# Order of the Pool engine's two tasks per pair in the involution loop: the low-part residue of the reduced features and the residual add

A Trainium2 kernel in raw Bass, reviewed for correctness before it was run.

## The reference

~~~python
import numpy as np
import jax
import jax.numpy as jnp
def _softmax(x, axis=-1):
    return jax.nn.softmax(x, axis=axis)
def _gelu(x):
    return jax.nn.gelu(x, approximate=True)
def _silu(x):
    return jax.nn.silu(x)
def _sigmoid(x):
    return jax.nn.sigmoid(x)
def _layernorm(x, axis=-1, eps=1e-05):
    m = jnp.mean(x, axis=axis, keepdims=True)
    v = jnp.var(x, axis=axis, keepdims=True)
    return (x - m) / jnp.sqrt(v + eps)
def _scatter_add(tgt, idx, src, axis=0):
    return tgt.at[idx].add(src)
def _segment_sum(src, seg, n):
    return jax.ops.segment_sum(src, seg, n)
kernel_name = 'mk_conv_preact_d2_conv_nhwc256_r4_504b0c'
def setup_inputs(seed: int=0):
    np.random.seed(seed)
    _w = jnp.asarray
    def _rec_inputs():
        import jax
        import jax.numpy as jnp
        _gk = jax.random.key(seed)
        x = 7.22e-05 + 1 * jax.random.normal(jax.random.fold_in(_gk, 1), (32, 32, 32, 64), jnp.float32)
        return x
    x = _rec_inputs()
    def _L0_conv_setup():
        import jax, jax.numpy as jnp
        import numpy as np
        K = 4
        STEPS = 3
        TOP_N = 2
        HEADS = 2
        DIM_HEAD = 16
        ROUTE_TEMP = 1.5
        C = 64
        def conv3x3(x, w, b):
            y = jax.lax.conv_general_dilated(x, w, window_strides=(1, 1), padding='SAME', dimension_numbers=('NHWC', 'HWIO', 'NHWC'))
            return y + b
        key = jax.random.key(seed)
        ks = jax.random.split(key, 8)
        B, H, W = (32, 32, 32)
        D = HEADS * DIM_HEAD
        glorot = jax.nn.initializers.glorot_uniform()
        x = jax.random.normal(ks[0], (B, H, W, C), dtype=jnp.float32)
        q = glorot(ks[1], (HEADS, DIM_HEAD), jnp.float32)
        Wk = glorot(ks[2], (C, D), jnp.float32)
        Wv = glorot(ks[3], (C, D), jnp.float32)
        Wmlp = glorot(ks[4], (D, K), jnp.float32)
        alpha = jnp.zeros((), jnp.float32)
        We = glorot(ks[5], (K * 3, 3, C, C), jnp.float32).reshape(K, 3, 3, C, C)
        be = jnp.zeros((K, C), jnp.float32)
        return {'x': x, 'q': q, 'Wk': Wk, 'Wv': Wv, 'Wmlp': Wmlp, 'alpha': alpha, 'We': We, 'be': be}
    _L0_conv_all = _L0_conv_setup()
    _L0_conv_in = {k: v for k, v in _L0_conv_all.items() if k in ('q', 'Wk', 'Wv', 'Wmlp', 'alpha', 'We', 'be')}
    del _L0_conv_all
    def _L1_conv_setup():
        import jax, jax.numpy as jnp
        import numpy as np
        F = 64
        K = 3
        G = 16
        RR = 4
        BN_EPS = 0.001
        key = jax.random.key(seed)
        ks = jax.random.split(key, 8)
        C = 64
        Cr = F // RR
        KKG = K * K * G
        s = lambda k, sh, fan: jax.random.normal(k, sh, jnp.float32) * (1.0 / np.sqrt(fan))
        return {'x': jax.random.normal(ks[0], (4, 32, 32, C), jnp.float32), 'Wr': s(ks[1], (C, Cr), C), 'br': jnp.zeros((Cr,), jnp.float32), 'gamma': jnp.ones((Cr,), jnp.float32), 'beta': jnp.zeros((Cr,), jnp.float32), 'mean': jax.random.normal(ks[2], (Cr,), jnp.float32) * 0.1, 'var': jax.random.uniform(ks[3], (Cr,), jnp.float32, 0.5, 1.5), 'Ws': s(ks[4], (Cr, KKG), Cr), 'bs': jnp.zeros((KKG,), jnp.float32), 'Wi': s(ks[5], (C, F), C), 'bi': jnp.zeros((F,), jnp.float32)}
    _L1_conv_all = _L1_conv_setup()
    _L1_conv_in = {k: v for k, v in _L1_conv_all.items() if k in ('Wr', 'br', 'gamma', 'beta', 'mean', 'var', 'Ws', 'bs', 'Wi', 'bi')}
    del _L1_conv_all
    return {'x': x, 'L0_conv_q': _L0_conv_in['q'], 'L0_conv_Wk': _L0_conv_in['Wk'], 'L0_conv_Wv': _L0_conv_in['Wv'], 'L0_conv_Wmlp': _L0_conv_in['Wmlp'], 'L0_conv_alpha': _L0_conv_in['alpha'], 'L0_conv_We': _L0_conv_in['We'], 'L0_conv_be': _L0_conv_in['be'], 'L1_conv_Wr': _L1_conv_in['Wr'], 'L1_conv_br': _L1_conv_in['br'], 'L1_conv_gamma': _L1_conv_in['gamma'], 'L1_conv_beta': _L1_conv_in['beta'], 'L1_conv_mean': _L1_conv_in['mean'], 'L1_conv_var': _L1_conv_in['var'], 'L1_conv_Ws': _L1_conv_in['Ws'], 'L1_conv_bs': _L1_conv_in['bs'], 'L1_conv_Wi': _L1_conv_in['Wi'], 'L1_conv_bi': _L1_conv_in['bi']}
def reference(x, L0_conv_q, L0_conv_Wk, L0_conv_Wv, L0_conv_Wmlp, L0_conv_alpha, L0_conv_We, L0_conv_be, L1_conv_Wr, L1_conv_br, L1_conv_gamma, L1_conv_beta, L1_conv_mean, L1_conv_var, L1_conv_Ws, L1_conv_bs, L1_conv_Wi, L1_conv_bi):
    import jax
    import jax.numpy as jnp
    def _L0_conv_ref(x, q, Wk, Wv, Wmlp, alpha, We, be):
        import jax, jax.numpy as jnp
        import numpy as np
        K = 4
        STEPS = 3
        TOP_N = 2
        HEADS = 2
        DIM_HEAD = 16
        ROUTE_TEMP = 1.5
        C = 64
        def conv3x3(x, w, b):
            y = jax.lax.conv_general_dilated(x, w, window_strides=(1, 1), padding='SAME', dimension_numbers=('NHWC', 'HWIO', 'NHWC'))
            return y + b
        B, H, W, Cc = x.shape
        S = H * W
        allowed = jnp.ones((B, K), x.dtype)
        last_oh = jax.nn.one_hot(jnp.full((B,), K - 1), K, dtype=x.dtype)
        scale = jnp.asarray(S, x.dtype)
        a = jax.nn.softplus(alpha)
        for t in range(STEPS):
            k = jnp.einsum('bhwc,cd->bhwd', x, Wk).reshape(B, S, HEADS, DIM_HEAD)
            v = jnp.einsum('bhwc,cd->bhwd', x, Wv).reshape(B, S, HEADS, DIM_HEAD)
            attn = jax.nn.softmax(jnp.einsum('nd,bsnd->bns', q, k) / jnp.sqrt(jnp.asarray(DIM_HEAD, x.dtype)), axis=-1)
            pooled = jnp.einsum('bns,bsnd->bnd', attn, v).reshape(B, HEADS * DIM_HEAD)
            logits = pooled @ Wmlp
            attn_map = attn.mean(axis=1).reshape(B, H, W, 1)
            masked_logits = jnp.where(allowed > 0.5, logits, jnp.asarray(-1000000000.0, x.dtype))
            weights = jax.nn.softmax(masked_logits / ROUTE_TEMP, axis=-1)
            top_vals, top_idx = jax.lax.top_k(weights, TOP_N)
            mask_oh = jax.nn.one_hot(top_idx, K, dtype=x.dtype).sum(axis=1)
            wm = weights * mask_oh
            wsel = wm / (wm.sum(axis=-1, keepdims=True) + 1e-09)
            x_mod = x * (1.0 + attn_map * scale * a)
            y = jnp.zeros_like(x)
            for e in range(K):
                ye = conv3x3(x_mod, We[e], be[e])
                y = y + wsel[:, e][:, None, None, None] * ye
            top1 = top_idx[:, 0]
            not_last = (top1 != K - 1).astype(x.dtype)
            delta = jax.nn.one_hot(top1, K, dtype=x.dtype) * not_last[:, None]
            allowed = jnp.clip(allowed - delta, 0.0, 1.0)
            allowed = jnp.maximum(allowed, last_oh)
            x = y
        return x
    def _L1_conv_ref(x, Wr, br, gamma, beta, mean, var, Ws, bs, Wi, bi):
        import jax, jax.numpy as jnp
        import numpy as np
        F = 64
        K = 3
        G = 16
        RR = 4
        BN_EPS = 0.001
        B, H, W, _ = x.shape
        KK = K * K
        r = jnp.einsum('bhwc,cd->bhwd', x, Wr) + br
        r = jax.nn.relu((r - mean) * jax.lax.rsqrt(var + BN_EPS) * gamma + beta)
        w = jnp.einsum('bhwd,dk->bhwk', r, Ws) + bs
        w = w.reshape(B, H, W, G, KK)[:, :, :, :, None, :]
        xi = jnp.einsum('bhwc,cf->bhwf', x, Wi) + bi
        pad = (K - 1) // 2
        xp = jnp.pad(xi, ((0, 0), (pad, pad), (pad, pad), (0, 0)))
        patches = jnp.stack([xp[:, i:i + H, j:j + W, :] for i in range(K) for j in range(K)], axis=3)
        patches = patches.reshape(B, H, W, G, F // G, KK)
        out = jnp.sum(w * patches, axis=-1)
        return out.reshape(B, H, W, F)
    def _gn(v, G=32, eps=1e-05):
        B_, H_, W_, C_ = v.shape
        g = v.reshape(B_, H_, W_, G, C_ // G)
        m = jnp.mean(g, axis=(1, 2, 4), keepdims=True)
        s = jnp.var(g, axis=(1, 2, 4), keepdims=True)
        return ((g - m) / jnp.sqrt(s + eps)).reshape(v.shape)
    def _ln_c(v, eps=1e-06):
        m = jnp.mean(v, axis=-1, keepdims=True)
        s = jnp.var(v, axis=-1, keepdims=True)
        return (v - m) / jnp.sqrt(s + eps)
    def _ln_t(v, eps=1e-05):
        m = jnp.mean(v, axis=-1, keepdims=True)
        s = jnp.var(v, axis=-1, keepdims=True)
        return (v - m) / jnp.sqrt(s + eps)
    def _to_tokens(v):
        B_, H_, W_, C_ = v.shape
        return v.reshape(B_, H_ * W_, C_)
    def _from_tokens(t, like):
        return t.reshape(like.shape)
    x = x + _L0_conv_ref(_gn(x), L0_conv_q, L0_conv_Wk, L0_conv_Wv, L0_conv_Wmlp, L0_conv_alpha, L0_conv_We, L0_conv_be)
    x = x + _L1_conv_ref(_gn(x), L1_conv_Wr, L1_conv_br, L1_conv_gamma, L1_conv_beta, L1_conv_mean, L1_conv_var, L1_conv_Ws, L1_conv_bs, L1_conv_Wi, L1_conv_bi)
    return x
_drawn_inputs = setup_inputs
def setup_inputs(seed=0):
    import zlib
    import numpy as np
    out = dict(_drawn_inputs(seed))
    spreads = {'L0_conv_be': (0.0, 0.1),
     'L1_conv_br': (0.0, 0.1),
     'L1_conv_gamma': (1.0, 0.2),
     'L1_conv_beta': (0.0, 0.1),
     'L1_conv_bs': (0.0, 0.1),
     'L1_conv_bi': (0.0, 0.1)}
    factors = {}
    for name, (base, spread) in spreads.items():
        noise = np.random.default_rng([zlib.crc32(name.encode()), seed]).standard_normal(out[name].shape)
        drawn = base * np.exp(spread * noise) if base else spread * noise
        out[name] = jnp.asarray(drawn.astype(out[name].dtype))
    for name, factor in factors.items():
        out[name] = (out[name] * factor).astype(out[name].dtype)
    return out
~~~

## The kernel before

This version passed the check below.

Parts that the change does not touch are left out, as marked.

~~~python
from contextlib import ExitStack
import numpy as np
import concourse.bass as bass
from concourse import mybir
F32 = mybir.dt.float32
F32R = mybir.dt.float32r
BF16 = mybir.dt.bfloat16
ALU = mybir.AluOpType
ACT = mybir.ActivationFunctionType
AX = mybir.AxisListType
B, H, W, C = 32, 32, 32, 64
S = H * W
NP = B // 2
GP = NP // 2
QP = GP // 2
HW = S // 2
PW = W + 2
PS = PW * PW
K = 4
HEADS, DH = 2, 16
D = HEADS * DH
STEPS = 3
PHASES = 2 * STEPS
QUADS = PHASES * QP
LAST = PHASES - 2
TEMP = 1.5
TAPS = 9
CR = 16
G16 = 16
GN_EPS = 1e-5
BN_EPS = 1e-3
PARTS = 3
AR = 96
RR = 98
TWO = 64
T = S // 128
CH = 4
# ... lines 38 to 55 left out
ATT_USES = att_uses()
SHORT = tuple(QP * p + j for p in range(1, PHASES) for j in (0, 2))
SHORT_FINAL = tuple(q for q in SHORT if q >= QP * LAST)
FINAL_PARTS = 2 * 2 * (2 * QP - len(SHORT_FINAL))
SPARE = 3
ROW = 3 * C
ROW_AT = (1, 0, 2)
# ... lines 63 to 77 left out
ROUTE_STEPS, LATE_STEPS = 20, 5
POW_STEP, WQ_STEP, GATE_STEP = 3, 9, 15
WSEL_STEP = 17
ZEROS = 4
CUT = H // 2 + 1
SMALL = (4 + K) * D + 29 + K
TOP = 2
GATHER_FROM = QP + 2
FORM_BLOCKS = 7
FORMS_WRITTEN = 3
EARLY = GP + 5
FIRST = (0, 2, 4, 6, 1, 3, 5, 7)
def chunk(c):
    return slice(c, GP, 2) if c < 2 else slice(CH * c, CH * c + CH)
ORDER = (0, 5, 1, 6, 2, 7, 3, 8, 4)
ROUNDS = ((0, 1), (2, 3), (4, 5), (6, 7), (8,))
ROUND_OF = [r for r, made in enumerate(ROUNDS) for _ in made]
PARTS_OF_SUM = 3
def build(nc, A, out):
    ctx = ExitStack()
    with ctx:
        def sb(name, shape, dt=F32):
            return ctx.enter_context(nc.sbuf_tensor(name, shape, dt))
        def sem(name):
            return ctx.enter_context(nc.semaphore(name))
# ... lines 103 to 147 left out
        forms = nc.dram_tensor("forms", (K, C, FORM_BLOCKS * ROW), F32, kind="Internal")
# ... lines 149 to 173 left out
        conv = ctx.enter_context(nc.psum_tensor("conv", [128, 2, S], F32))
        att = ctx.enter_context(nc.psum_tensor("att", [128, 2, S], F32))
# ... lines 176 to 313 left out
        CONSTS = [
# ... lines 315 to 318 left out
        LATE_CONSTS = [(st_sum, A["c_sum"]), (st_ws[AR:RR, :], A["bs"].partition_broadcast(2))]
        LATE_CONSTS += [(st_ws[CR * a:CR * a + CR, :], A["Ws"]) for a in range(2 * PARTS)]
        BLOCKS = [(wi[64 * n:64 * n + 64, 64 * n:64 * n + 64], A["Wi"]) for n in range(2)]
        BLOCKS += [(wr[64 * n:64 * n + 64, 32 * a + CR * n:32 * a + CR * n + CR], A["Wr"])
                   for n in range(2) for a in range(2)]
        CONSTS_IN = 16 * (len(CONSTS) + len(BLOCKS))
# ... lines 325 to 400 left out
        def _(eng):
# ... lines 402 to 511 left out
            def project(k, s, m):
                if not (isinstance(m, int) and m == 0):
                    eng.wait_ge(misc_free, m)
                eng.wait_ge(xn_ready, k + 1)
# ... lines 516 to 679 left out
            def expand(k, s, i):
# ... lines 681 to 685 left out
                for h, cols in halves():
                    if not (isinstance(k, int) and k == 0 and i < 2):
                        eng.wait_ge(prod_ready, 2 * (e - 2) + h + 1)
                    nc.tensor.matmul(conv[:, unit, cols], wse[:, ORDER[i], :], rstk[s][0:RR, cols],
# ... lines 690 to 705 left out
            def involve(k, s, first=False, last=False):
# ... lines 707 to 710 left out
                expand(k, s, 1)
                if not last:
                    project(k + 1, 1 - s, m)
                expand(k, s, 2)
                if not first:
                    add_up(k - 1, 3)
                    add_up(k - 1, 4)
                for i in (3, 4, 5):
                    expand(k, s, i)
                if not last:
                    project_xi(k + 1, 1 - s, m + 1)
                add_up(k, 0)
                expand(k, s, 6)
                expand(k, s, 7)
                if not first:
                    turn_back(k - 1, m if last else m + 2)
                expand(k, s, 8)
# ... lines 728 to 749 left out
        def _(eng):
# ... lines 751 to 896 left out
            for p in range(1, PHASES):
                for j in range(QP):
# ... lines 899 to 909 left out
                    if p < PHASES - 1 and j == 3:
                        round_attention(p + 1, 1)
                        round_attention(p + 1, 2)
                    if p < LAST and q not in SHORT:
                        for h in range(2):
                            empty_conv(q, h)
# ... lines 916 to 934 left out
            def empty_r(k, s, m):
                eng.wait_ge(misc_full, m + 1)
                if not (isinstance(k, int) and k == 0):
                    eng.wait_ge(rstk_ready, k)
                for h, cols in halves():
# ... lines 940 to 950 left out
            def empty_pix(k, s, m):
                eng.wait_ge(misc_full, m + 1)
                if not (isinstance(k, int) and k < 2):
                    eng.wait_ge(stored[s], (k - s) * 16)
                nc.scalar.activation(pix[s], att[:, 1, :].rearrange("p (t c) -> p t c", t=T), ACT.Copy)\
                    .then_inc(misc_free, 1)
            def involve(k, s, first=False, last=False):
                m = 2 if first else 3 * k + 2
                if not last:
                    empty_r(k + 1, 1 - s, m)
                if not first:
                    empty_sum(k - 1)
                if not last:
                    empty_xi(1 - s, m + 1)
                if not (isinstance(k, int) and k >= NP - 2):
                    normalise2(k + 2, s)
                if not first:
                    empty_pix(k - 1, 1 - s, m if last else m + 2)
            normalise2(0, 0)
# ... lines 970 to 991 left out
        def _(eng):
# ... lines 993 to 1345 left out
            combine(4)
            modulate(4)
            sum_rows(4)
            permuted(1)
            subtract_rows(4)
            pick_experts(1)
            for p in range(1, PHASES):
                for j in range(QP):
                    q = QP * p + j
                    attended = p < PHASES - 1
                    if q == QUADS - 1:
                        use = Use("gn", 4)
                        group_norm(att[:, use.unit, 0:2 * GP], slice(0, GP), GP, (att_full[use.unit], use.full), (att_free[use.unit], use.freed))
                        eng.wait_ge(late_lo, 2)
                        hi_of = wse[:, :, :].rearrange("p a b -> p (a b)")
                        v.scalar_tensor_tensor(hi_of, hi_of.bitcast(F32), masks[:, 3:4], st_bd.rearrange("p t c -> p (t c)"),
                                               ALU.mult, ALU.add).then_inc(wse_ready, 1)
                    if q - 1 in SHORT:
                        finish_rows(q - 1, 1)
                    elif q - 1 >= QP * LAST:
                        final(q - 1, 1)
                    if j == 3 and attended:
                        reduce_attention(p + 1, 0)
                    if q - 1 in SHORT_FINAL:
                        add_residual(q - 1)
                    if q + 1 < QUADS:
                        if j == 1 and attended:
                            read_logits(p + 1)
                            shift_logits(p + 1)
                        (combine_two if q + 1 >= GATHER_FROM else combine)(q + 1)
                        if j == 0 and attended:
                            row_max(p + 1)
                            weigh(p + 1)
                        if q in SHORT:
                            middle_rows(q)
                        if j == 3 and attended:
                            reduce_attention(p + 1, 1)
                            permuted(p + 1)
                        if q >= QP * LAST and q not in SHORT and j == 3:
                            final(q, 0)
                        modulate(q + 1)
                        if q in SHORT:
                            finish_rows(q, 0)
                        elif q >= QP * LAST and j < 3:
                            final(q, 0)
                        if q + 1 in SHORT:
                            sum_rows(q + 1)
                            subtract_rows(q + 1)
                    if q == QUADS - 1:
                        final(q, 0)
                        final_stats(q - 1)
            final(QUADS - 1, 1)
            eng.wait_ge(final_emptied, FINAL_PARTS)
            def product(k, s, i, first):
                e = k * TAPS + i
                unit = (s * TAPS + i) % 2
                kh, kw = divmod(ORDER[i], 3)
                if i == 0:
                    eng.wait_ge(misc_free, 2 if first else 3 * k + 1)
                if not first:
                    eng.wait_ge(sum_done, (k - 1) * len(ROUNDS) + ROUND_OF[i] + 1)
                for h in range(2):
                    rows = slice(16 * h, 16 * h + 16)
                    eng.wait_ge(exp_full, 2 * e + h + 1)
                    v.tensor_tensor(img(prod[i])[:, rows, :], img(conv[:, unit, :])[:, rows, :],
                                    xip[s][:, kh + 16 * h:kh + 16 * h + 16, kw:kw + W], ALU.mult).then_inc(prod_ready, 1)
            def involve(k, s, first=False):
                for i in range(TAPS):
                    product(k, s, i, first)
                    if first and i in (1, 3):
                        channel_stats(slot(QUADS - 1, i // 2))
            involve(0, 0, first=True)
            group_norm(att[:, 1, 0:2 * GP], slice(GP, NP), GP, (misc_full, 5), (misc_free, 5))
            with eng.Fori(0, GP - 1) as i:
                involve(2 * i + 1, 1)
                involve(2 * i + 2, 0)
            involve(NP - 1, 1)
            eng.wait_ge(sum_done, len(ROUNDS) * NP)
            eng.wait_ge(fin_ready, NP - 1)
            eng.wait_ge(misc_free, 3 * NP)
            for n in range(2):
                rows, bank = sum_of(n, 0)
                v.tensor_tensor(fin[own[n], 0:HW], att[rows, 0, bank], xin[own[n], NP - 1, 0:HW], ALU.add).then_inc(last_added, 1)
            for n in range(2):
                eng.wait_ge(last_copied, n + 1)
                v.tensor_tensor(fin[own[n], HW:S], fin[own[n], HW:S], xin[own[n], NP - 1, HW:S], ALU.add).then_inc(last_added, 1)
            eng.wait_ge(last_turned, 2)
            eng.wait_ge(stored[1], (NP - 2) * 16)
            v.tensor_copy(pix[1][:, T // 2:T, :], att[:, 1, HW:S].rearrange("p (t c) -> p t c", t=T // 2)).then_inc(last_emptied[1], 1)
        @block.gpsimd
        def _(eng):
            v = nc.gpsimd
            v.memset(minus_one[:, :], -1.0).then_inc(pool_step, 1)
            v.memset(mhalf[:, :], -0.5).then_inc(setup_pool, 1)
            v.memset(xpad[:, :, :, :], 0.0).then_inc(pads_in, 1)
            eng.wait_ge(pads_in, 1)
            eng.wait_ge(setup_pool, 1)
            def inverse_root(c, pairs, n):
                eng.wait_ge(variance_ready, c + 1)
                v.tensor_tensor(rstd[:, pairs], variance[:, pairs], mhalf[:, 0:n], ALU.pow)\
                    .then_inc(inverse_ready, 1)
                eng.wait_ge(inverse_ready, c + 1)
                v.tensor_tensor(nmr[:, pairs], negmean[:, pairs], rstd[:, pairs], ALU.mult)\
                    .then_inc(nmr_ready, 1)
            for c in range(2):
                inverse_root(c, chunk(c), CH)
            eng.wait_ge(setup, POW_STEP)
            eng.wait_ge(nmr_ready, 2)
            v.tensor_tensor(rsc[:, 2:3], rsc[:, 0:1], mhalf[:, 0:1], ALU.pow).then_inc(setup_pool, 1)
            eng.wait_ge(setup_pool, 2)
            inverse_root(2, chunk(2), CH)
            inverse_root(3, chunk(3), CH)
            eng.wait_ge(nmr_ready, 4)
            def row_forms():
                middle, upper, lower, plus = (experts[:, :, n * ROW:(n + 1) * ROW] for n in range(4))
                eng.wait_ge(consts_in, CONSTS_IN)
                v.tensor_tensor(plus, upper, lower, ALU.add).then_inc(forms_ready, 1)
                eng.wait_ge(forms_ready, 1)
                v.tensor_tensor(plus, plus, middle, ALU.add).then_inc(forms_ready, 1)
                eng.wait_ge(forms_ready, 2)
                v.tensor_scalar(plus, plus, 0.5, None, ALU.mult).then_inc(forms_ready, 1)
                eng.wait_ge(forms_ready, 3)
                eng.wait_ge(shift_full, 1)
                v.tensor_tensor(minus_forms[:, :, :], plus, middle, ALU.subtract).then_inc(forms_ready, 1)
            def bc(ap, axis, shape):
                return ap.unsqueeze(axis).to_broadcast(shape)
            ps = Steps(eng, pool_step)
            ps.start(1)
            eng.wait_ge(pool_step, 1)
            def fold(to, source, op):
                ps.then(v.tensor_tensor(rt[:, 6, :, 0:2], source[:, :, 0:2], source[:, :, 2:4], op))
                return to, rt[:, 6, :, 0], rt[:, 6, :, 1], op
            def route_beside(p):
                sh = [128, GP, K]
                ps.start(ps.base + ps.n)
                eng.wait_ge(rexp_ready, p + 1)
                ps.then(v.tensor_tensor(*fold(rs[:, 1, :], rt[:, 3, :, :], ALU.add)))
                w = rt[:, 4, :, :]
                ps.then(v.tensor_tensor(rs[:, 2, :], rs[:, 1, :], minus_one[:, :], ALU.pow))
                ps.then(v.tensor_tensor(w, rt[:, 3, :, :], bc(rs[:, 2, :], 2, sh), ALU.mult))
                full = [128, GP, K, K]
                wj, we = bc(w, 2, full), bc(w, 3, full)
                ps.then(v.tensor_tensor(cmp[:, 2, :, :, :], wj, we, ALU.subtract))
                ps.then(v.tensor_scalar(cmp[:, 0, :, :, :], cmp[:, 2, :, :, :], 0.0, None, ALU.is_gt))
                ps.then(v.tensor_scalar(cmp[:, 1, :, :, :], cmp[:, 2, :, :, :], 0.0, None, ALU.is_equal))
                ps.then(v.tensor_tensor(cmp[:, 2, :, :, :], cmp[:, 1, :, :, :], bc(earlier[:, :, :], 1, full), ALU.mult))
                ps.then(v.tensor_tensor(cmp[:, 1, :, :, :], cmp[:, 2, :, :, :], cmp[:, 0, :, :, :], ALU.add))
                ps.then(v.tensor_tensor(cmp[:, 0, :, :, 0:2], cmp[:, 1, :, :, 0:2], cmp[:, 1, :, :, 2:4], ALU.add))
                ps.then(v.tensor_tensor(rt[:, 5, :, :], cmp[:, 0, :, :, 0], cmp[:, 0, :, :, 1], ALU.add))
                ranked = [128, GP, TOP, K]
                own_rank, taken, half = cmp[:, 1, :, 0:TOP, :], cmp[:, 2, :, 0:TOP, :], cmp[:, 0, :, 0:TOP, 0:2]
                v.tensor_scalar(own_rank[:, :, 0, :], rt[:, 5, :, :], 0.5, None, ALU.is_lt)
                ps.then(v.tensor_scalar(own_rank[:, :, 1, :], rt[:, 5, :, :], 1.0, None, ALU.is_equal))
                ps.then(v.tensor_tensor(taken, own_rank, ramp.unsqueeze(1).unsqueeze(1).to_broadcast(ranked), ALU.mult))
                ps.then(v.tensor_tensor(half, taken[:, :, :, 0:2], taken[:, :, :, 2:4], ALU.add))
                ps.then(v.tensor_tensor(cmp[:, 0, :, 0:TOP, 2], half[:, :, :, 0], half[:, :, :, 1], ALU.add))
                v.tensor_copy(top_at[:, p % 2, :, :], cmp[:, 0, :, 0:TOP, 2]).then_inc(top_ready, 1)
                ps.then(v.tensor_scalar(rt[:, 6, :, :], rt[:, 5, :, :], 1.5, None, ALU.is_lt))
                ps.then(v.tensor_tensor(rt[:, 7, :, :], w, rt[:, 6, :, :], ALU.mult))
                ps.then(v.tensor_tensor(*fold(rs[:, 3, :], rt[:, 7, :, :], ALU.add)))
                ps.then(v.tensor_scalar(rs[:, 4, :], rs[:, 3, :], 1e-9, None, ALU.add))
                ps.then(v.tensor_tensor(rs[:, 5, :], rs[:, 4, :], minus_one[:, :], ALU.pow))
                v.tensor_tensor(wsel[:, p % 2, :, :], rt[:, 7, :, :], bc(rs[:, 5, :], 2, sh), ALU.mult).then_inc(wsel_ready, 1)
                eng.wait_ge(wsel_ready, p - 1)
                ps.then(v.tensor_tensor(taken, own_rank, bc(wsel[:, p % 2, :, :], 2, ranked), ALU.mult))
                eng.wait_ge(top_ready, p)
                ps.then(v.tensor_tensor(half, taken[:, :, :, 0:2], taken[:, :, :, 2:4], ALU.add))
                v.tensor_tensor(top_weight[:, p % 2, :, :], half[:, :, :, 0], half[:, :, :, 1], ALU.add).then_inc(top_weighed, 1)
                ps.then(v.tensor_scalar(rt[:, 0, :, :], rt[:, 5, :, :], 0.5, None, ALU.is_lt))
                ps.then(v.tensor_tensor(rt[:, 1, :, 0:K - 1], allowed[:, p % 2, :, 0:K - 1], rt[:, 0, :, 0:K - 1], ALU.subtract))
                ps.then(v.tensor_scalar(pack[:, p % 2, :, 1:K], rt[:, 1, :, 0:K - 1], 0.0, 1.0, ALU.max, ALU.min))
                ps.then(v.tensor_tensor(rt[:, 2, :, :], wsel[:, p % 2, :, :], bc(be_s[:, :], 1, sh), ALU.mult))
                v.tensor_tensor(*fold(pack[:, p % 2, :, 0], rt[:, 2, :, :], ALU.add)).then_inc(pack_ready, 1)
            row_forms()
            for p in range(2, PHASES):
                route_beside(p)
            eng.wait_ge(late_setup, LATE_STEPS - 1)
            bd = st_bd.rearrange("p t c -> p (t c)")
            v.tensor_tensor(bd, bd, wse[:, :, :].rearrange("p a b -> p (a b)").bitcast(F32), ALU.subtract).then_inc(late_lo, 1)
            eng.wait_ge(late_lo, 1)
            v.tensor_scalar(bd, bd, masks[:, 2:3], None, ALU.mult).then_inc(late_lo, 1)
            modulated(eng, QUADS - 1)
            for n in range(2):
                v.memset(xip[n], 0.0).then_inc(pads_zeroed, 1)
                eng.wait_ge(pads_zeroed, 2 * n + 1)
                v.memset(rstk[n][AR:RR, :].bitcast(F32), 1.0).then_inc(pads_zeroed, 1)
                eng.wait_ge(pads_zeroed, 2 * n + 2)
            inverse_root(4, slice(0, GP), GP)
            def r_lo(k, s):
                if isinstance(k, int) and k == 0:
                    eng.wait_ge(nmr_ready, 5)
                eng.wait_ge(rhi_ready, k + 1)
                v.tensor_tensor(rstk[s][32:64, :], r64[32:64, :], rstk[s][32:64, :].bitcast(F32), ALU.subtract)\
                    .then_inc(rstk_ready, 1)
                eng.wait_ge(rstk_ready, k + 1)
            def finish(k):
                eng.wait_ge(sum_emptied, PARTS_OF_SUM * (k + 1))
                v.tensor_tensor(fin, fin, xin[:, k, :], ALU.add).then_inc(fin_ready, 1)
                eng.wait_ge(fin_ready, k + 1)
            def involve(k, s, first=False, last=False):
                if not first:
                    finish(k - 1)
                if not last:
                    r_lo(k + 1, 1 - s)
            eng.wait_ge(late_lo, 2)
            r_lo(0, 0)
            involve(0, 0, first=True)
            inverse_root(5, slice(GP, NP), GP)
            with eng.Fori(0, GP - 1) as i:
                involve(2 * i + 1, 1)
                involve(2 * i + 2, 0)
            involve(NP - 1, 1, last=True)
def constants():
    row = np.arange(128)
    group, n, m, k = row // 32, row // 16 % 2, row // 8 % 2, row % 4
    pair = 2 * group + n
    heads_of = ((pair % QP)[:, None, None] == np.arange(QP)[:, None]) & (m[:, None, None] == np.arange(2))
    heads_of &= (k < PARTS)[:, None, None]
    ch = np.arange(128)
    total = np.zeros((2, C, TAPS + 1, 32), np.float32)
    for t in range(TAPS):
        for c in range(C):
            upper, o = divmod((t * C + c) // TAPS, 32)
            total[:, c, t + upper if t == TAPS // 2 else t + (t > TAPS // 2), o] = 1
    row = np.arange(RR)
    low = ((row >= 64) & (row < 96)) | (row == 97)
    masks = np.stack([(row % 32 < CR) | (row >= AR), (row % 32 >= CR) | (row >= AR), low, ~low], 1).astype(np.float32)
    return {
        "c_map": np.repeat(heads_of[..., None], C, 3).reshape(128, -1).astype(np.uint16) * np.uint16(BF16_ONE),
        "c_ident": np.eye(128, dtype=np.float32),
        "c_wide": np.concatenate([
            np.where(ch[:, None] // 2 == ch // 2, 0.5, 0), m[:, None] == ch // 64,
            np.repeat((heads_of & (k == 0)[:, None, None])[:, 0, :, None], C, 2).reshape(128, -1)], 1).astype(np.float32),
        "c_sum": total.reshape(2 * C, -1),
        "c_masks": masks,
    }
def small_constants(a):
    row = np.arange(128)
    pair, k = 2 * (row // 32) + row // 16 % 2, row % 4
    pick = (pair[:, None, None] == np.arange(GP)[:, None]) & (k[:, None, None] == np.arange(K))
    below = np.stack([-((k == 1) | (k == 2)).astype(np.float32), -(k == 2).astype(np.float32)], 1)
    def both(v):
        return np.tile(v, (2, 1))
    def all_rows(v):
        return np.tile(v.reshape(1, -1), (128, 1))
    rpar = np.stack([a["L1_conv_" + n] for n in ("br", "gamma", "beta", "mean", "var")], 1)
    return np.ascontiguousarray(np.concatenate([
        both(a["L0_conv_Wk"]), both(a["L0_conv_Wv"]), all_rows(a["L0_conv_q"]), all_rows(a["L0_conv_Wmlp"]),
        pick.reshape(128, -1), both(a["L0_conv_be"].T), all_rows(np.tril(np.ones((K, K)), -1)),
        np.tile(rpar, (128 // CR, 1)), below, all_rows(a["L0_conv_alpha"]), both(a["L1_conv_bi"].reshape(C, 1)),
        all_rows(np.arange(K)),
    ], 1).astype(np.float32))
def kernel(**inputs):
    import concourse.bacc as bacc
    from concourse.bass_utils import run_bass_kernel_spmd
    a = {n: np.ascontiguousarray(v) for n, v in inputs.items()}
    arrays = {
        "x": a["x"].reshape(B, S, C),
        "We": np.tile(np.ascontiguousarray(a["L0_conv_We"].reshape(K, 3, 3, C, C)[:, [1, 0, 2]].reshape(K * TAPS, C, C).transpose(1, 0, 2)).reshape(C, -1), (2, 1)),
        "c_small": small_constants(a),
        "Wr": a["L1_conv_Wr"], "Ws": a["L1_conv_Ws"], "bs": a["L1_conv_bs"], "Wi": a["L1_conv_Wi"],
        **constants(),
    }
    nc = bacc.Bacc("TRN2", target_bir_lowering=False, num_devices=1)
    A = {n: nc.dram_tensor("in_" + n, v.shape, mybir.dt.from_np(v.dtype), kind="ExternalInput").ap()
         for n, v in arrays.items()}
    out = nc.dram_tensor("out", (B, S, C), F32, kind="ExternalOutput").ap()
    build(nc, A, out)
    r = run_bass_kernel_spmd(nc, [{"in_" + n: v for n, v in arrays.items()}], core_ids=[0])
    return r.results[0]["out"].reshape(B, H, W, C)
~~~

## The change

In each trip of the last layer's loop, Pool makes the low half of the next pair's split reduced features (`r_lo`) and adds the residual to the previous pair's sum (`finish`). The change issues `r_lo(k + 1, 1 - s)` first. This matches ScalarE, which empties the next pair's features before the previous pair's sum. The next pair's expansion operand is then ready earlier, without waiting for `sum_emptied`.

~~~diff
--- before.py
+++ after.py
@@ -1542,12 +1542,12 @@
                 eng.wait_ge(sum_emptied, PARTS_OF_SUM * (k + 1))
                 v.tensor_tensor(fin, fin, xin[:, k, :], ALU.add).then_inc(fin_ready, 1)
                 eng.wait_ge(fin_ready, k + 1)
             def involve(k, s, first=False, last=False):
+                if not last:
+                    r_lo(k + 1, 1 - s)
                 if not first:
                     finish(k - 1)
-                if not last:
-                    r_lo(k + 1, 1 - s)
             eng.wait_ge(late_lo, 2)
             r_lo(0, 0)
             involve(0, 0, first=True)
             inverse_root(5, slice(GP, NP), GP)
~~~

## The check

The check is the build for the chip, then a run in the instruction-level simulator with its race detector on. The run must end, and the outputs must be finite and agree with the reference within bounds. The ways it can end:

A. it passes
B. a data race: two accesses to the same memory (SBUF, PSUM or DRAM) that nothing orders, a PSUM bank conflict among them
C. a semaphore race: a wait that different increments can meet, or an increment or clear that is not ordered with a wait and can change what the wait sees
D. deadlock or hang: instructions wait on each other for ever, whether the build finds the cycle, the simulator stops, or the run times out
E. NaN or inf turns up in an output or on the way
F. wrong values: finite, but they differ from the reference by more than the check allows
G. a read of memory that was never written or still holds another tile's data, or an access out of bounds
H. the build refuses the kernel: no space, an operand or instruction that the hardware rules do not allow, or a check of the builder such as low-precision accumulation
I. the chip stops the program with an error

## The review, before the run

Only trips with both tasks change, k = 1 to 14, all inside `Fori(0, GP - 1)`. `involve(0, first=True)` still runs only `r_lo(1, 1)`, and `involve(15, last=True)` only `finish(14)`. Operands, counts and wait values stay the same. What remains is whether the new order closes a cycle, or whether something relied on `finish(k-1)` preceding `r_lo(k+1)`.

**Deadlock (first risk).**
- `r_lo(k+1)` waits `rhi_ready >= k+2`, raised by ScalarE's `empty_r(k+1)`. That is the first item of ScalarE's trip k, ahead of `empty_sum(k-1)`.
- `empty_r(k+1)` needs `rstk_ready >= k+1`, which is `r_lo(k)` from Pool's previous trip. It also needs `misc_full >= 3k+3`, which comes from `project(k+1)`.
- TensorE issues `project(k+1)` after `expand(k,s,1)` and before `add_up(k-1,3)`. It waits `misc_free >= 3k+2`.
- That count completes with `empty_pix(k-2)` in trip k-1, so it needs `turn_back(k-2)` and `finish(k-2)`. Pool runs `finish(k-2)` in trip k-1, before `r_lo(k+1)`.
- With k = 1, `misc_free` 5 is two initial empties, two from trip 0 and one from VectorE's second `group_norm`. None needs `finish(0)`.
- With k = 2, the target is 8: trip 1 adds `empty_r(2)`, `empty_xi(2)` and `empty_pix(0)`. The last needs `finish(0)`, which Pool runs in trip 1.
- `finish(k-1)` then waits `sum_emptied >= 3k` from `empty_sum(k-1)`, behind `add_up(k-1,4)`. Nothing shown on that path waits for `rstk_ready >= k+2`. No cycle appears.

**`rstk[1-s]` reuse.** TensorE read this buffer in `expand(k-1)`. `project(k+1)` follows those matmuls in TensorE order; its completion raises `misc_full`, and only then does ScalarE write and raise `rhi_ready`. The sum wait was not needed for this.

**`r64`, single buffer.** ScalarE overwrites it for pair k+2 only after `eng.wait_ge(rstk_ready, k)` with k replaced by k+2. `r_lo(k+1)` has then finished reading.

**Did the old order hide a weak `rhi_ready`?** Formerly `sum_emptied` also proved that `empty_r(k+1)` was complete. But `r_lo(0, 0)` and `r_lo(1, 1)` never had a `finish` ahead of them and passed with `rhi_ready` as the only wait on `empty_r`. The left-out lines of `empty_r` are the place deserving least trust, though those two calls use the same protocol.

**`fin`.** `finish(k-1)` keeps its `sum_emptied` wait. `turn_back(k-1)` sits in TensorE's trip k, before any wait for `rstk_ready >= k+2`, so the old order could not have protected it and it must wait on `fin_ready`. The next ScalarE write, `empty_sum(k)`, follows `empty_pix(k-1)`, which waits `misc_full` from `turn_back(k-1)`. The tail keeps `eng.wait_ge(fin_ready, NP - 1)`.

**Pool to Pool.** The tasks share no data: one uses `r64` and `rstk`, the other `fin` and `xin`. Each still ends with a wait on its own completion (`rstk_ready, k + 1` and `fin_ready, k + 1`). This closes the hazard between Q7 cores that the Trainium skill's GPSIMD Engine Reference describes.

**Semaphores.** In the code shown, `rstk_ready` and `fin_ready` are incremented only by Pool, in the same order within each. By the last pair `rstk_ready` is 16; `fin_ready` ends at 15. No wait gains a second source.

**`inverse_root(5, ...)`.** It still precedes the loop, so `nmr_ready` 6 is available before pair 8 is normalised.

**Numerics, bounds, build.** The same instructions run on the same operands and dtypes, with the same loop expressions. PSUM is not touched by Pool.

Chances: A 94, B 2, C 1, D 2, E 0, F 0.5, G 0, H 0.5, I 0.
Forecast: A

## The result

The version failed with a data race.

~~~text
RaceCondition: Serialization hazard (Pool instruction with Q7 core 2 reading SBUF partitions 32-47 then Pool instruction with Q7 core 0 reading SBUF partitions 32-47): the earlier instruction is Pool instruction #165 and engine Pool is only synchronized with Pool instructions through #164 when the current instruction issues; two Q7 cores both reading, or both writing, the same 16 SBUF partitions at the same time can corrupt data and hang the Pool engine (seen on trn2 hardware). Make the Pool engine wait for the earlier instruction's completion before it issues the current one.
Earlier instruction:
I-9008 :  PL TensorTensor wait:S[inverse_ready]>=6 out=[dt.float32@nmr_set+8:[[16, 128], [1, 8]]] in=[dt.float32@negmean_set+8:[[16, 128], [1, 8]], dt.float32@rstd_set+8:[[16, 128], [1, 8]]] op=AluOpType.mult  update:S[nmr_ready]++1
Current instruction:
I-9019 :  PL TensorTensor wait:S[rhi_ready]>=R[Pool_tmp_9016] out=[dt.float32r@rstack_set+65536:[[2048, 32], [1, 1024]]] in=[dt.float32@x_set+532480:[[16384, 32], [1, 1024]], dt.float32@rstack_set+65536:[[2048, 32], [1, 1024]]] op=AluOpType.subtract  update:S[rstk_ready]++1
~~~

## The repair

A later version passed the same check. Against the failing version:

~~~diff
--- before.py
+++ after.py
@@ -1545,18 +1545,19 @@
             def involve(k, s, first=False, last=False):
                 if not last:
                     r_lo(k + 1, 1 - s)
                 if not first:
                     finish(k - 1)
             eng.wait_ge(late_lo, 2)
             r_lo(0, 0)
             involve(0, 0, first=True)
             inverse_root(5, slice(GP, NP), GP)
+            eng.wait_ge(nmr_ready, 6)
             with eng.Fori(0, GP - 1) as i:
                 involve(2 * i + 1, 1)
                 involve(2 * i + 2, 0)
             involve(NP - 1, 1, last=True)
 def constants():
     row = np.arange(128)
     group, n, m, k = row // 32, row // 16 % 2, row // 8 % 2, row % 4
     pair = 2 * group + n
     heads_of = ((pair % QP)[:, None, None] == np.arange(QP)[:, None]) & (m[:, None, None] == np.arange(2))
~~~

## Why

The two instructions can be named from their operands. I-9008 writes `nmr_set+8`, eight columns on 128 partitions, and waits `inverse_ready >= 6`. That is the multiply in `inverse_root(5, slice(GP, NP), GP)`, the last Pool instruction before the loop.

I-9019 writes `rstack_set+65536` on 32 partitions. With a row of 2048, 65536 is partition 32, column 0, so this is `rstk[0][32:64]`. Its wait value is in a register, so it belongs to the loop body. It is the `r_lo(k + 1, 1 - s)` of `involve(2 * i + 1, 1)`, which is `r_lo(2, 0)` on the first trip.

The multiply covers all 128 partitions, and by the message core 2 reads partitions 32-47 for it. `r_lo` starts at partition 32, and there core 0 reads partitions 32-47. So, by the message, the core follows an instruction's own start partition, and the same 16 partitions pass from one core to another.

`inverse_root` ends at `.then_inc(nmr_ready, 1)` with no wait. The multiply's own `inverse_ready` wait proves only the power op before it, which fits "through #164" against #165. `r_lo(2, 0)` then waits `rhi_ready >= 3`, a ScalarE count. On the visible chain this needs `project(2)`, `xn_ready >= 3` and `misc_free >= 5`. None of these is the multiply's `nmr_ready` increment; that value is used for pairs 8 to 15 only.

Before the change the first Pool instruction of the loop was `finish(0)`: `v.tensor_tensor(fin, fin, xin[:, k, :], ALU.add)`. It reads `xin[:, k, :]` from partition 0, so each core keeps its own partitions after the multiply.

Then came `eng.wait_ge(fin_ready, k + 1)`. The Trainium skill's TensorE page says each Q7 core is strict FIFO, so the completion of `finish(0)` also implies that the multiply is done on every core. `r_lo(2, 0)` issued only after that wait. The swap removed this incidental fence at one place, the loop's entry. Inside the loop every Pool task still ends with a wait on its own completion.

The code fences the same transition elsewhere. `r_lo` has `eng.wait_ge(nmr_ready, 5)` for k = 0, which covers `inverse_root(4, ...)`. The shifted memsets of `rstk[n][AR:RR, :]` stand between two `pads_zeroed` waits.

The repair is the single line `eng.wait_ge(nmr_ready, 6)` after `inverse_root(5, ...)`. The six `inverse_root` calls raise `nmr_ready` once each, so 6 is exactly that multiply's completion. Pool holds there before it issues anything from the loop. This is a real order between the two instructions, not a silenced check, and it keeps the new order of `r_lo` and `finish`. The repair diff contains no other change.

Restoring the old order would also pass, as the version before the change shows. The evidence does not settle how often the two instructions would overlap in time, or whether the multiply would in practice always be over first.

## On a chip

The tool message says that two Q7 cores reading the same 16 partitions at once can corrupt data and hang the Pool engine, and that this was seen on trn2 hardware, so harm is possible. The Trainium skill's GPSIMD Engine Reference supports the overlap in time, since consecutive Pool instructions are no barrier between cores, but the core numbering by start partition and the harm from two reads rest on the message alone. No chip run of this kernel is shown, so its likelihood here is open.

## The review in hindsight

The review went wrong under "Pool to Pool": "Each still ends with a wait on its own completion ... This closes the hazard between Q7 cores". That holds for `r_lo` and `finish` against each other. It was not checked for the instruction in front of the loop, which after the swap has a new successor.

The review did look at that instruction: "It still precedes the loop, so `nmr_ready` 6 is available before pair 8 is normalised". It asked only who uses the value, not whether Pool had seen the multiply complete.

"The tasks share no data" was also the wrong test. The reported conflict is over partitions, between disjoint tensors, and it is of a read against a read.

The code gave the clue. `inverse_root` ends on an increment without a wait, and `rstk[s][32:64]` starts at partition 32. `r_lo` itself carries `eng.wait_ge(nmr_ready, 5)` for k = 0, although `r_lo` uses neither `nmr` nor `rstd`. That guard against `inverse_root(4, ...)` has no counterpart for `inverse_root(5, ...)` once `finish` no longer comes first. The read-against-read rule and the core numbering by start partition stand plainly only in the tool's message.

The deadlock trace and the buffer checks are not contradicted by the repaired version, which keeps the new order and passed.

## What to carry to other kernels

When Pool instructions are reordered, check every new neighbour pair, including the last instruction before a loop and the first one inside it. A wait that looks unrelated to an instruction's operands, or a task with its own completion wait, may be the fence; before moving it, find what it covered.
